# Start-up computation of the merged 7x7 by 1x1 filter weights on TensorE, with its PSUM banks, staging tile and semaphores

A Trainium2 kernel in raw Bass, reviewed for correctness before it was run.

## The reference

~~~python
import numpy as np
import jax
import jax.numpy as jnp
def _softmax(x, axis=-1):
    return jax.nn.softmax(x, axis=axis)
def _gelu(x):
    return jax.nn.gelu(x, approximate=True)
def _silu(x):
    return jax.nn.silu(x)
def _sigmoid(x):
    return jax.nn.sigmoid(x)
def _layernorm(x, axis=-1, eps=1e-5):
    m = jnp.mean(x, axis=axis, keepdims=True)
    v = jnp.var(x, axis=axis, keepdims=True)
    return (x - m) / jnp.sqrt(v + eps)
def _scatter_add(tgt, idx, src, axis=0):
    return tgt.at[idx].add(src)
def _segment_sum(src, seg, n):
    return jax.ops.segment_sum(src, seg, n)
kernel_name = 'mk_conv_seq_d2_conv_nchw256_8c8d96'
def setup_inputs(seed: int = 0):
    np.random.seed(seed)
    _w = jnp.asarray
    def _rec_inputs():
        import jax
        import jax.numpy as jnp
        _gk = jax.random.key(seed)
        x = -0.0002928 + 1 * jax.random.normal(jax.random.fold_in(_gk, 1), (4, 256, 64, 64), jnp.float32)
        return x
    x = _rec_inputs()
    def _L0_conv_setup():
        import jax, jax.numpy as jnp
        import numpy as np
        from jax import lax
        B, C, H, W = (4, 256, 64, 64)
        DN = ('NCHW', 'OIHW', 'NCHW')
        key = jax.random.key(seed)
        k1, k2, k3, k4, k5 = jax.random.split(key, 5)
        x = jax.random.normal(k1, (B, C, H, W), dtype=jnp.float32)
        w1 = jax.random.normal(k2, (128, C, 7, 7), dtype=jnp.float32) * 0.02
        b1 = jax.random.normal(k3, (128,), dtype=jnp.float32) * 0.02
        w2 = jax.random.normal(k4, (49, 128, 1, 1), dtype=jnp.float32) * 0.02
        b2 = jax.random.normal(k5, (49,), dtype=jnp.float32) * 0.02
        return {'x': x, 'w1': w1, 'b1': b1, 'w2': w2, 'b2': b2}
    _L0_conv_all = _L0_conv_setup()
    _L0_conv_in = {k: v for k, v in _L0_conv_all.items() if k in ('w1', 'b1', 'w2', 'b2', )}
    del _L0_conv_all
    def _L1_conv_setup():
        import jax, jax.numpy as jnp
        import numpy as np
        EPS = 1e-05
        def _conv(x, w, stride=1, pad=0):
            return jax.lax.conv_general_dilated(x, w, window_strides=(stride, stride), padding=[(pad, pad), (pad, pad)], dimension_numbers=('NCHW', 'OIHW', 'NCHW'))
        def _bn_train(x, gamma, beta):
            mean = x.mean(axis=(0, 2, 3), keepdims=True)
            var = x.var(axis=(0, 2, 3), keepdims=True)
            xn = (x - mean) * jax.lax.rsqrt(var + EPS)
            return gamma[None, :, None, None] * xn + beta[None, :, None, None]
        key = jax.random.key(seed)
        ks = jax.random.split(key, 4)
        N, Cin, H, W = (32, 256, 56, 56)
        mid = 64
        return {'x': jax.random.normal(ks[0], (N, Cin, H, W), jnp.float32), 'w1': jax.random.normal(ks[1], (mid, Cin, 1, 1), jnp.float32), 'g1': jnp.ones((mid,), jnp.float32), 'b1': jnp.zeros((mid,), jnp.float32), 'w2': jax.random.normal(ks[2], (mid, mid, 3, 3), jnp.float32), 'g2': jnp.ones((mid,), jnp.float32), 'b2': jnp.zeros((mid,), jnp.float32), 'w3': jax.random.normal(ks[3], (4 * mid, mid, 1, 1), jnp.float32), 'g3': jnp.ones((4 * mid,), jnp.float32), 'b3': jnp.zeros((4 * mid,), jnp.float32)}
    _L1_conv_all = _L1_conv_setup()
    _L1_conv_in = {k: v for k, v in _L1_conv_all.items() if k in ('w1', 'g1', 'b1', 'w2', 'g2', 'b2', 'w3', 'g3', 'b3', )}
    del _L1_conv_all
    return {
        "x": x,
        "L0_conv_w1": _L0_conv_in["w1"],
        "L0_conv_b1": _L0_conv_in["b1"],
        "L0_conv_w2": _L0_conv_in["w2"],
        "L0_conv_b2": _L0_conv_in["b2"],
        "L1_conv_w1": _L1_conv_in["w1"],
        "L1_conv_g1": _L1_conv_in["g1"],
        "L1_conv_b1": _L1_conv_in["b1"],
        "L1_conv_w2": _L1_conv_in["w2"],
        "L1_conv_g2": _L1_conv_in["g2"],
        "L1_conv_b2": _L1_conv_in["b2"],
        "L1_conv_w3": _L1_conv_in["w3"],
        "L1_conv_g3": _L1_conv_in["g3"],
        "L1_conv_b3": _L1_conv_in["b3"],
    }
def reference(x, L0_conv_w1, L0_conv_b1, L0_conv_w2, L0_conv_b2, L1_conv_w1, L1_conv_g1, L1_conv_b1, L1_conv_w2, L1_conv_g2, L1_conv_b2, L1_conv_w3, L1_conv_g3, L1_conv_b3):
    import jax
    import jax.numpy as jnp
    def _L0_conv_ref(x, w1, b1, w2, b2):
        import jax, jax.numpy as jnp
        import numpy as np
        from jax import lax
        B, C, H, W = (4, 256, 64, 64)
        DN = ('NCHW', 'OIHW', 'NCHW')
        k = lax.conv_general_dilated(x, w1, window_strides=(1, 1), padding=[(6, 6), (6, 6)], rhs_dilation=(2, 2), dimension_numbers=DN) + b1[None, :, None, None]
        k = lax.conv_general_dilated(k, w2, window_strides=(1, 1), padding=[(0, 0), (0, 0)], dimension_numbers=DN) + b2[None, :, None, None]
        attn = jax.nn.softmax(k, axis=1)
        xp = jnp.pad(x, ((0, 0), (0, 0), (6, 6), (6, 6)))
        shifts = jnp.stack([xp[:, :, 2 * u:2 * u + x.shape[2], 2 * v:2 * v + x.shape[3]] for u in range(7) for v in range(7)], axis=1)
        return jnp.einsum('bkchw,bkhw->bchw', shifts, attn)
    def _L1_conv_ref(x, w1, g1, b1, w2, g2, b2, w3, g3, b3):
        import jax, jax.numpy as jnp
        import numpy as np
        EPS = 1e-05
        def _conv(x, w, stride=1, pad=0):
            return jax.lax.conv_general_dilated(x, w, window_strides=(stride, stride), padding=[(pad, pad), (pad, pad)], dimension_numbers=('NCHW', 'OIHW', 'NCHW'))
        def _bn_train(x, gamma, beta):
            mean = x.mean(axis=(0, 2, 3), keepdims=True)
            var = x.var(axis=(0, 2, 3), keepdims=True)
            xn = (x - mean) * jax.lax.rsqrt(var + EPS)
            return gamma[None, :, None, None] * xn + beta[None, :, None, None]
        residual = x
        h = jax.nn.relu(_bn_train(_conv(x, w1, 1, 0), g1, b1))
        h = jax.nn.relu(_bn_train(_conv(h, w2, 1, 1), g2, b2))
        h = _bn_train(_conv(h, w3, 1, 0), g3, b3)
        return jax.nn.relu(h + residual)
    def _gn(v, G=32, eps=1e-5):
        B_, C_, H_, W_ = v.shape
        g = v.reshape(B_, G, C_ // G, H_, W_)
        m = jnp.mean(g, axis=(2, 3, 4), keepdims=True)
        s = jnp.var(g, axis=(2, 3, 4), keepdims=True)
        return ((g - m) / jnp.sqrt(s + eps)).reshape(v.shape)
    def _ln_c(v, eps=1e-6):
        m = jnp.mean(v, axis=1, keepdims=True)
        s = jnp.var(v, axis=1, keepdims=True)
        return (v - m) / jnp.sqrt(s + eps)
    def _ln_t(v, eps=1e-5):
        m = jnp.mean(v, axis=-1, keepdims=True)
        s = jnp.var(v, axis=-1, keepdims=True)
        return (v - m) / jnp.sqrt(s + eps)
    def _to_tokens(v):
        B_, C_, H_, W_ = v.shape
        return v.reshape(B_, C_, H_ * W_).transpose(0, 2, 1)
    def _from_tokens(t, like):
        B_, C_, H_, W_ = like.shape
        return t.transpose(0, 2, 1).reshape(B_, C_, H_, W_)
    x = _L0_conv_ref(x, L0_conv_w1, L0_conv_b1, L0_conv_w2, L0_conv_b2)
    x = _L1_conv_ref(x, L1_conv_w1, L1_conv_g1, L1_conv_b1, L1_conv_w2, L1_conv_g2, L1_conv_b2, L1_conv_w3, L1_conv_g3, L1_conv_b3)
    return x
_drawn_inputs = setup_inputs
def setup_inputs(seed=0):
    import zlib
    import numpy as np
    out = dict(_drawn_inputs(seed))
    spreads = {'L1_conv_g1': (1.0, 0.2),
     'L1_conv_b1': (0.0, 0.1),
     'L1_conv_g2': (1.0, 0.2),
     'L1_conv_b2': (0.0, 0.1),
     'L1_conv_g3': (1.0, 0.2),
     'L1_conv_b3': (0.0, 0.1)}
    factors = {'L0_conv_b1': 8.0}
    for name, (base, spread) in spreads.items():
        noise = np.random.default_rng([zlib.crc32(name.encode()), seed]).standard_normal(out[name].shape)
        drawn = base * np.exp(spread * noise) if base else spread * noise
        out[name] = jnp.asarray(drawn.astype(out[name].dtype))
    for name, factor in factors.items():
        out[name] = (out[name] * factor).astype(out[name].dtype)
    return out
~~~

## The kernel before

This version passed the check below.

Parts that the change does not touch are left out, as marked.

~~~python
from contextlib import ExitStack
import numpy as np
import concourse.bass as bass
from concourse import mybir
F32 = mybir.dt.float32
F32R = mybir.dt.float32r
ALU = mybir.AluOpType
ACT = mybir.ActivationFunctionType
AX_X = mybir.AxisListType.X
P = 128
B, C, H, W = 4, 256, 64, 64
CB = C // P
K = 7
KK = K * K
KP = KK - 1
MID0 = 128
SH, SW = H // 2, W // 2
SPX = SH * SW
HALF = SPX // 2
HR = SH // 2
PAD = K // 2
NT = SH // 4
MID1 = 64
STEPS = 4 * B
EPS = 1e-5
H2_DVE = 2
X1_SLOTS = 6
PAIRS = 2 * B
XC = W + 2 * PAD + 2
XLEN = SH * XC + 6
NF = K * KP
BANK = 10 * KP
JN = SW // 4 + 1
SIG = 4 * JN * 16
TWO, ONE, MINUS, HALF1, MHALF, ZERO, INF = range(7)
TAPS = {TWO: (0, 1), ONE: (2, 3), MINUS: (4, 5), HALF1: (6, 7), MHALF: (8, 9), ZERO: (10, 11), INF: (12,)}
NW = 13
DIRECT = {0: 10, 3: 12, 4: 11}
PART, WHOLE = 0, 1
SUMS = {3: [(PART, 0, 4.0, 2, 0), (PART, 1, 4.0, 3, 1), (WHOLE, 0, 2.0, 1, 0),
# ... lines 41 to 45 left out
WHOLES = [t[1] for v in (3, 6) for t in SUMS[v] if t[0] == WHOLE]
MADE = {3: len(SUMS[3]), 6: len(SUMS[3]) + len(SUMS[6])}
WHOLE_AT = [n + 1 for n, t in enumerate(SUMS[3] + SUMS[6]) if t[0] == WHOLE]
ORDER = [(TWO, 0), (ONE, 0), (MINUS, 0), (TWO, 1), (ONE, 1), (MINUS, 1), (HALF1, 0), (MHALF, 0), (HALF1, 1), (MHALF, 1),
         (ZERO, 0), (INF, 0), (ZERO, 1), (INF, 1)]
BANKS = {TWO: 0, ONE: 1, MINUS: 2, HALF1: 1, MHALF: 2, ZERO: 0, INF: 1}
CHUNKS = len(ORDER)
NCHUNK = PAIRS * CHUNKS
RING = 5
XBUFS = 3
XT_SLOTS = 6
TBUFS = 2
SLOTS = CHUNKS // 2
LAG = 3
DRAIN = STEPS - LAG
PXB = 12 * SW
TSTRIDE = PXB + 4
PXSTRIDE = 2 * NT * TSTRIDE - 4
BANDS = P * (PXSTRIDE + 4)
WIN = 10
def window(h, t):
    return max(4 * t - PAD, HR * h), min(4 * t + 4 + PAD, HR * h + HR)
TILES = [[t for t in range(NT) if window(h, t)[0] < window(h, t)[1]] for h in range(2)]
UNITS = [(h, t) for h in range(2) for t in TILES[h]]
def chunk_of(k):
    s, c = divmod(k, CHUNKS)
    return s, ORDER[c][0], ORDER[c][1]
def chunk_at(s, point, cb):
    return CHUNKS * s + ORDER.index((point, cb))
BY_POOL = (ONE, MINUS)
def signals(k):
    mine = chunk_of(k)[1] in BY_POOL
    return sum((chunk_of(i)[1] in BY_POOL) == mine for i in range(k + 1))
(C_ONE, C_SUM, C_DIFF, C_TWO), C_HALF, C_MHALF, C_ZERO, C_INF, COMBOS = range(4), 7, 11, 15, 16, 17
def build(nc, x, w1, b1, w2, b2, v1, g1, c1, v2, g2, c2, v3, g3, c3, out):
    bands = nc.dram_tensor("bands", (BANDS,), F32, kind="Internal").ap()
    x1_dram = nc.dram_tensor("x1_dram", (STEPS, CB, P, SPX), F32, kind="Internal").ap()
    y1_dram = nc.dram_tensor("y1_dram", (STEPS, MID1, SPX), F32, kind="Internal").ap()
    top = ExitStack()
    with top:
        def sem(name):
            return top.enter_context(nc.semaphore(name))
        def sb(stack, name, shape, dt=F32):
            return stack.enter_context(nc.sbuf_tensor(name, shape, dt))
        ps = top.enter_context(nc.psum_tensor("ps", [P, 8, 512], F32))
        psR = [ps[:, 0, :], ps[:, 1, :]]
        psXT, psB, psU = ps[:, 5, :], ps[:, 6, :], ps[:, 7, :]
        psW = [ps[:, 3, :], ps[:, 4, :], ps[:, 7, :], ps[:, 6, :]]
        ident = sb(top, "ident", [P, P])
        gavg = sb(top, "gavg", [P, P])
        stats1 = sb(top, "stats1", [MID1, 2 * STEPS, 6])
        bn = sb(top, "bn", [P, 8])
        l0 = ExitStack()
        w_hi = sb(l0, "w_hi", [P, CB, NW, NF], F32R)
        w_lo = sb(l0, "w_lo", [P, CB, NW, NF], F32R)
        ring = sb(l0, "ring", [P, RING, 2, SIG], F32R)
        xbuf = sb(l0, "xbuf", [P, XBUFS, XLEN])
        pairs2 = sb(l0, "pairs2", [P, 4 * 8 * JN * 4])
        whole = sb(l0, "whole", [P, TBUFS, SIG])
        l0r = ExitStack()
        v1pack = sb(l0r, "v1pack", [P, CB, P], F32R)
        bias = sb(l0r, "bias", [P, BANK])
        wide = sb(l0r, "wide", [P, 4, 4, K * SW])
        up = sb(l0r, "up", [P, 4, 3 * KP])
        dn = sb(l0r, "dn", [P, 4, 3 * KP])
        edge = sb(l0r, "edge", [P, 8])
        inside = sb(l0r, "inside", [P, 4, K])
        smx = sb(l0r, "smx", [P, 3, 16])
        w2T = sb(l0r, "w2T", [P, KP])
        l0a = ExitStack()
        w1raw = sb(l0a, "w1raw", [P, CB, P, KK])
        wf = sb(l0a, "wf", [P, K, NF])
        wpart = sb(l0a, "wpart", [P, 2, NF])
        wsum = sb(l0a, "wsum", [P, 3, NF])
        w2raw = sb(l0a, "w2raw", [KK, P])
        v1raw = sb(l0a, "v1raw", [MID1, C])
        b1s = sb(l0a, "b1s", [P, 1])
        b1bc = sb(l0a, "b1bc", [P, P])
        ones = sb(l0a, "ones", [1, P])
        b2row = sb(l0a, "b2row", [1, KP])
        b2raw = sb(l0a, "b2raw", [1, KK])
        l0a.close()
        l0b = ExitStack()
        xq = sb(l0b, "xq", [P, 2, CB, 8, W])
        xT_hi = sb(l0b, "xT_hi", [P, XT_SLOTS, C], F32R)
        xT_lo = sb(l0b, "xT_lo", [P, XT_SLOTS, C], F32R)
        band_hi = sb(l0b, "band_hi", [P, 4, WIN, SW], F32R)
        band_lo = sb(l0b, "band_lo", [P, 4, WIN, SW], F32R)
        x1 = sb(l0b, "x1", [P, CB, HALF])
        x1_hi = sb(l0b, "x1_hi", [P, CB, HALF], F32R)
        x1_lo = sb(l0b, "x1_lo", [P, CB, HALF], F32R)
        y1 = sb(l0b, "y1", [MID1, 2, HALF])
        logit = sb(l0b, "logit", [P, 4, BANK])
        me = sb(l0b, "me", [P, BANK])
        mo = sb(l0b, "mo", [P, BANK])
        probs = sb(l0b, "probs", [P, 4, 4, KK])
        raw = sb(l0b, "raw", [P, NT, PXB])
        l0b.close()
        l0r.close()
        l0.close()
        l1 = ExitStack()
        y = sb(l1, "y", [P, 8, SPX])
        v2_hi = sb(l1, "v2_hi", [P, 6, P], F32R)
        v2_lo = sb(l1, "v2_lo", [P, 6, P], F32R)
        v3_hi = sb(l1, "v3_hi", [P, 2, C], F32R)
        v3_lo = sb(l1, "v3_lo", [P, 2, C], F32R)
        v3raw = sb(l1, "v3raw", [P, CB, 2, MID1])
        v2raw = sb(l1, "v2raw", [MID1, 2, MID1 * 9])
        stats = sb(l1, "stats", [P, 16, 6])
        mv = sb(l1, "mv", [P, 16])
        scale = sb(l1, "scale", [P, 4])
        shift = sb(l1, "shift", [P, 4])
        l0d = ExitStack()
        xq2 = sb(l0d, "xq2", [P, 4, CB, 8, W])
        xT2_hi = sb(l0d, "xT2_hi", [P, NT, C], F32R)
        xT2_lo = sb(l0d, "xT2_lo", [P, NT, C], F32R)
        band2_hi = sb(l0d, "band2_hi", [P, NT, WIN, SW], F32R)
        band2_lo = sb(l0d, "band2_lo", [P, NT, WIN, SW], F32R)
        x1_2 = sb(l0d, "x1_2", [P, CB, HALF])
        x1_2_hi = sb(l0d, "x1_2_hi", [P, CB, HALF], F32R)
        x1_2_lo = sb(l0d, "x1_2_lo", [P, CB, HALF], F32R)
        y1_2 = sb(l0d, "y1_2", [MID1, 2, HALF])
        l0d.close()
        h2s = ExitStack()
        h2_hi = sb(h2s, "h2_hi", [P, 8, SPX], F32R)
        h2_lo = sb(h2s, "h2_lo", [P, 8, SPX], F32R)
        stats3 = sb(h2s, "stats3", [P, CB, 32, 6])
        h2s.close()
        h1_hi = sb(l1, "h1_hi", [P, B, 2, SH + 1, SW + 2], F32R)
        h1_lo = sb(l1, "h1_lo", [P, B, 2, SH + 1, SW + 2], F32R)
        x1in = sb(l1, "x1in", [P, X1_SLOTS, 4, SPX])
        l1.close()
        outs = [y[:, 4 * k:4 * k + 4, :].rearrange("p i e -> p (i e)").rearrange("p (r c) -> p r c", c=W) for k in range(2)]
        zeroed, consts, masked = sem("zeroed"), sem("consts"), sem("masked")
        small_loaded, bn_loaded, w1_loaded = sem("small_loaded"), sem("bn_loaded"), [sem("w1_loaded0"), sem("w1_loaded1")]
        bands_zero, edge_done = sem("bands_zero"), sem("edge_done")
        prep_pe, prep_dve = sem("prep_pe"), sem("prep_dve")
        weff_done, whi_done, wf_done, wlo_done = sem("weff_done"), sem("whi_done"), sem("wf_done"), sem("wlo_done")
        v1_hi_done, v1_lo_done = sem("v1_hi_done"), sem("v1_lo_done")
        wmade, wsum_hi_done, wsum_lo_done = sem("wmade"), sem("wsum_hi_done"), sem("wsum_lo_done")
        x_loaded = [sem(f"x_loaded{i}") for i in range(XBUFS)]
        pads_done, a_done, b_done, c_done = sem("pads_done"), sem("a_done"), sem("b_done"), sem("c_done")
        sig_dve, sig_pool, sig_step = sem("sig_dve"), sem("sig_pool"), sem("sig_step")
        sig_hi_done, sig_lo_done, chunk_done = sem("sig_hi_done"), sem("sig_lo_done"), sem("chunk_done")
        comb_done, spilled, add_done = sem("comb_done"), sem("spilled"), sem("add_done")
        max_done, sub_done, exp_done = sem("max_done"), sem("sub_done"), sem("exp_done")
        norm_done, probs_done = sem("norm_done"), sem("probs_done")
        scattered, raw_loaded = sem("scattered"), [sem("raw_loaded0"), sem("raw_loaded1")]
        bt_done, band_hi_done, band_lo_done = sem("bt_done"), sem("band_hi_done"), sem("band_lo_done")
        xq_loaded = [sem("xq_loaded0"), sem("xq_loaded1")]
        xq2_loaded = [sem(f"xq2_loaded{i}") for i in range(4)]
        xt_done, xT_hi_done, xT_lo_done = sem("xt_done"), sem("xT_hi_done"), sem("xT_lo_done")
        unit_done, x1_hi_done, x1_done, x1_lo_done = sem("unit_done"), sem("x1_hi_done"), sem("x1_done"), sem("x1_lo_done")
        y_done, yhalf_done, y1_done = sem("y_done"), sem("yhalf_done"), sem("y1_done")
        y1_stat = sem("y1_stat")
        x1_stored, y1_stored = [sem("x1_stored0"), sem("x1_stored1")], [sem("y1_stored0"), sem("y1_stored1")]
        v_loaded = sem("v_loaded")
        y_loaded, borders, corners, vt_done, v_hi_done, v_lo_done = sem("y_loaded"), sem("borders"), sem("corners"), sem("vt_done"), sem("v_hi_done"), sem("v_lo_done")
        bn_dve, bn_pe, bn_act = sem("bn_dve"), sem("bn_pe"), sem("bn_act")
        relu1, h1_hi_done, h1_lo_done = sem("relu1"), sem("h1_hi_done"), sem("h1_lo_done")
        relu2, h2_hi_done, h2_lo_done, h2_lo_pool = sem("relu2"), sem("h2_hi_done"), sem("h2_lo_done"), sem("h2_lo_pool")
        c2_done, c2_copied, c2_stat = sem("c2_done"), sem("c2_copied"), sem("c2_stat")
        c3_done, c3_stat = sem("c3_done"), sem("c3_stat")
        f_done, f_added, f_out = sem("f_done"), sem("f_added"), sem("f_out")
        x1_back = [sem(f"x1_back{k}") for k in range(X1_SLOTS)]
# ... lines 211 to 235 left out
        def last_unit(t):
            return max(i for i, (h, tt) in enumerate(UNITS) if tt == t)
        def band_cols(t):
            return (P if t == 0 else SW), (2 * P if t == NT - 1 else 3 * P - SW)
# ... lines 240 to 279 left out
        def psX(g, h):
            return [ps[:, 0, :], ps[:, 1, :]] if second(g, h) else [ps[:, 3, :], ps[:, 4, :]]
        def x1_of(g, h):
            return (x1_2, x1_2_hi, x1_2_lo) if second(g, h) else (x1, x1_hi, x1_lo)
# ... lines 284 to 312 left out
        take("proj", STEPS - 1, 1)
        turn_of = {t[0:3]: n for n, t in enumerate(turns)}
        def turn_bank(kind, g, i):
            return ps[:, turns[turn_of[kind, g, i]][3], :]
        def take_bank(eng, kind, g, i):
            n = turn_of[kind, g, i]
# ... lines 319 to 349 left out
        def _(sp):
# ... lines 351 to 363 left out
            sp.dma_start(b2raw[:, :], b2.rearrange("(a k) -> a k", a=1)).then_inc(small_loaded, 16)
            for kb in range(CB):
                sp.dma_start(w1raw[:, kb, :, :].rearrange("p c t -> p (c t)"),
                             w1[:, kb * P:(kb + 1) * P, :, :].rearrange("o c u v -> o (c u v)")
                             ).then_inc(w1_loaded[kb], 16)
                if kb == 0:
                    for i in range(CB):
                        load_x(i)
# ... lines 372 to 378 left out
            for g in range(2):
                for i, t in enumerate((g1, c1, g2, c2)):
                    sp.dma_start(bn[64 * g:64 * g + 64, i:i + 1], t.rearrange("(p a) -> p a", a=1)).then_inc(bn_loaded, 16)
            for i, t in enumerate((g3, c3)):
                for cb in range(CB):
                    sp.dma_start(bn[:, 4 + 2 * i + cb:5 + 2 * i + cb],
# ... lines 385 to 404 left out
            def spill(s, first):
# ... lines 406 to 408 left out
                cols = slice(1, 3) if first == 1 else slice(0, 4, 3)
                sp.dma_start(up[0:P - 2, cols, :], logit[2:P, cols, 0:3 * KP]).then_inc(spilled, 16)
                sp.dma_start(dn[2:P, cols, :], logit[0:P - 2, cols, BANK - 3 * KP:BANK]).then_inc(spilled, 16)
            def scatter(s):
                sp.wait_ge(probs_done, s + 1)
# ... lines 414 to 437 left out
            def load_y(i):
                n, a, b = i // 4, (i // 2) % 2, i % 2
                sp.wait_ge(y1_stored[i % 2], 16 * (i // 2 + 1))
                sp.dma_start(y[64 * a:64 * a + 64, 2 * n + b, :], y1_dram[i]).then_inc(y_loaded, 16)
            def half(q):
                conv, first, image, tail, coming, soft = schedule(q)
                if soft is not None:
# ... lines 445 to 470 left out
            for q in range(2 * PAIRS):
                half(q)
            spill(PAIRS - 1, 0)
            load_v()
# ... lines 475 to 511 left out
        def _(pool):
            for t in (ident[:, :], gavg[:, :], up[:, :, :], dn[:, :, :], smx[:, :, :]):
                pool.memset(t, 0.0).then_inc(consts, 1)
            for t in (ones[:, :], inside[:, :, :]):
# ... lines 516 to 520 left out
            pool.wait_ge(consts, 11)
            puts = [(ident[:, :], 1.0, 0), (gavg[:, :], 0.5, 0), (gavg[:, :], 0.5, 64), (gavg[:, :], 0.5, -64)]
            for i, (t, value, off) in enumerate(puts):
                if i:
                    pool.wait_ge(masked, i)
# ... lines 526 to 598 left out
            pool.wait_ge(y1_stat, 2 * STEPS)
            for i, (a, e) in enumerate(((1, 0), (0, SH))):
                if i:
                    pool.wait_ge(borders, 2)
                for t in (h1_hi, h1_lo):
                    pool.memset(t[64 * a:64 * a + 64, :, :, e, 1:SW + 1].bitcast(F32), 0.0).then_inc(borders, 1)
            pool.wait_ge(borders, 4)
            for t in (h1_hi, h1_lo):
                for e in (0, SW + 1):
                    pool.memset(t[:, :, :, :, e:e + 1].bitcast(F32), 0.0).then_inc(borders, 1)
            for i in range(H2_DVE, 8):
                pool.wait_ge(h2_hi_done, i + 1)
                pool.tensor_tensor(h2_lo[:, i, :], y[:, i, :], h2_hi[:, i, :].bitcast(F32), ALU.subtract
                                   ).then_inc(h2_lo_pool, 1)
        @block.scalar
        def _(act):
            def copy(dst, src):
                return act.activation(dst, src, ACT.Copy)
            act.wait_ge(prep_pe, 3)
            for kb in range(CB):
                copy(v1pack[:, kb, 0:MID1], psXT[:, kb * MID1:(kb + 1) * MID1]).then_inc(v1_hi_done, 1)
            act.wait_ge(consts, 11)
            def sig_hi(k):
                made(act, k)
                if k >= RING:
                    act.wait_ge(chunk_done, k - RING + 1)
                copy(split(k, 0), positions(whole[:, k % TBUFS, :], 0, 2)).then_inc(sig_hi_done, 1)
            def whole_hi(i):
                cb, j = divmod(i, len(WHOLES))
                act.wait_ge(wmade, MADE[6] * cb + WHOLE_AT[j])
                copy(w_hi[:, cb, WHOLES[j], :], wsum[:, i % 3, :]).then_inc(wsum_hi_done, 1)
            for i in range(CB * K):
                cb, v = divmod(i, K)
                act.wait_ge(weff_done, i + 1)
                if v in DIRECT:
                    copy(w_hi[:, cb, DIRECT[v], :], psW[i % 4][:, 0:NF]).then_inc(whi_done, 1)
                if cb:
                    act.wait_ge(wmade, MADE[3] if v <= 3 else MADE[6])
                copy(wf[:, v, :], psW[i % 4][:, 0:NF]).then_inc(wf_done, 1)
                if 1 <= i <= RING - 3:
                    sig_hi(i - 1)
                if v in (4, 5):
                    for j in range(3 * (v - 4), min(3 * (v - 3), 5)):
                        whole_hi(len(WHOLES) * cb + j)
                if (cb, v) == (0, 4):
                    sig_hi(RING - 3)
                if (cb, v) == (1, 5):
                    sig_hi(3)
                if v == 6:
                    for j in range(5, 10):
                        whole_hi(len(WHOLES) * cb + j)
            def x_hi(g, h):
                act.wait_ge(unit_done, len(UNITS) * g + (5 if h == 0 else 10))
                if before_half(g, h):
                    act.wait_ge(y_done, before_half(g, h))
                for cb in range(CB):
                    copy(x1_of(g, h)[1][:, cb, :], psX(g, h)[cb]).then_inc(x1_hi_done, 1)
            def x_out(g, h):
                if g > DRAIN:
                    act.wait_ge(x1_stored[h], 16 * g)
                elif h == 1 and g < DRAIN:
# ... lines 660 to 662 left out
                for cb in range(CB):
                    if late(g, h):
                        act.wait_ge(x1_lo_done, 4 * g + 2 * h + cb + 1)
                    copy(x1_of(g, h)[0][:, cb, :], psX(g, h)[cb]).then_inc(x1_done, 1)
                act.wait_ge(x1_done, 4 * g + 2 * h + 2)
                act.dma_start(x1_dram[g][:, :, h * HALF:(h + 1) * HALF].rearrange("b p e -> p b e"),
                              x1_of(g, h)[0][:, :, :]).then_inc(x1_stored[h], 16)
            def xT(g, pt):
                act.wait_ge(xt_done, 4 * g + pt + 1)
                wait_xT(act, g, pt)
                copy(xT_pair(g, pt)[0], turn_bank("x", g, pt).rearrange("p (t c) -> p t c", c=C)).then_inc(xT_hi_done, 1)
            def bandhi(g, t):
                act.wait_ge(bt_done, NT * g + t + 1)
                wait_slot(act, g, t)
                lo, hi = band_cols(t)
                copy(by_fours(band_at(g, t)[0][:, band_rows(t), :]), window_of(turn_bank("band", g, t)[:, lo:hi])).then_inc(band_hi_done, 1)
            def yhalf(g, h):
                act.wait_ge(y_done, 2 * g + h + 1)
                if g > DRAIN:
                    act.wait_ge(y1_stored[g % 2], 16 * (g // 2))
                elif 0 < g < DRAIN:
                    act.wait_ge(y1_stored[(g - 1) % 2], 16 * ((g + 1) // 2))
                copy(y1_of(g)[:, h, :], turn_bank("proj", g, h)[MID1:P, :]).then_inc(yhalf_done, 1)
            def exponentials(s):
                act.wait_ge(sub_done, s + 1)
                act.activation(probs[:, :, :, 0], smx[:, 1, :].rearrange("p (w r) -> p w r", r=4), ACT.Exp, scale=-1.0).then_inc(exp_done, 1)
                act.activation(probs[:, :, :, 1:KK], probs[:, :, :, 1:KK], ACT.Exp).then_inc(exp_done, 1)
            def half(q):
                conv, first, image, tail, coming, soft = schedule(q)
                for part in range(2 * SLOTS):
# ... lines 693 to 742 left out
            def prepare():
                act.wait_ge(corners, 4)
                act.wait_ge(vt_done, 2)
                for a in range(2):
                    rows = slice(64 * a, 64 * a + 64)
                    for dst, ty in v2_blocks(v2_hi)[3 * a:3 * a + 3]:
                        copy(dst, v2_of(rows, ty)).then_inc(v_hi_done, 1)
                    copy(v3_hi[rows, a, :], psR[1][rows, C:2 * C]).then_inc(v_hi_done, 1)
            for q in range(2 * PAIRS):
                half(q)
            for g in range(DRAIN, STEPS):
                drain(g)
# ... lines 755 to 765 left out
            for i in range(8):
# ... lines 767 to 771 left out
                for a in range(2):
                    copy(h1_part(h1_hi, i, a), y_part(i, a)).then_inc(h1_hi_done, 1)
            act.wait_ge(h1_lo_done, 16)
            for k in range(16):
                act.wait_ge(c2_done, k + 1)
                copy(y[:, k // 2, (k % 2) * HALF:(k % 2 + 1) * HALF], ps[:, k % 8, :]).then_inc(c2_copied, 1)
            root(2, BN2_ROOT)
            act.wait_ge(bn_dve, BN2_END)
            for i in range(8):
# ... lines 781 to 783 left out
                act.wait_ge(relu2, i + 1)
                copy(h2_hi[:, i, :], y[:, i, :]).then_inc(h2_hi_done, 1)
            root(3, BN3_ROOT)
            act.wait_ge(bn_dve, BN3_END)
            for u in range(8):
                cb = u % 2
                for k in range(8):
                    h, a, b = k // 4, (k // 2) % 2, k % 2
                    act.wait_ge(f_added, 8 * u + k + 1)
                    if u >= 2 and k % 4 == 0:
                        act.wait_ge(out_stored[u % 2], 16 * (2 * (u // 2 - 1) + 2))
                    act.activation(outs[u % 2][:, 32 * h + a:32 * h + 32:2, b::2],
                                   x1in[:, u % X1_SLOTS, 2 * a + b, h * HALF:(h + 1) * HALF].rearrange("p (r c) -> p r c", c=SW),
                                   ACT.Relu, bias=shift[:, 2 + cb:3 + cb]).then_inc(f_out, 1)
        @block.tensor
        def _(pe):
            def mm3(dst, l_hi, l_lo, r_hi_, r_lo_, first, last, **kw):
                pe.matmul(dst, l_hi, r_hi_, start=first, stop=False, **kw)
                pe.matmul(dst, l_hi, r_lo_, start=False, stop=False, **kw)
                return pe.matmul(dst, l_lo, r_hi_, start=False, stop=last, **kw)
            pe.wait_ge(masked, 4)
            pe.wait_ge(small_loaded, 64)
            pe.transpose(psU[:, 0:KK], w2raw[:, :], ident[0:KK, 0:KK]).then_inc(prep_pe, 1)
            for kb in range(CB):
                pe.transpose(psXT[:, kb * MID1:(kb + 1) * MID1], v1raw[:, kb * P:(kb + 1) * P],
                             ident[0:MID1, 0:MID1]).then_inc(prep_pe, 1)
            pe.wait_ge(prep_dve, 3)
            pe.matmul(psB[:, 0:KP], b1bc[:, :], w2T[:, :], start=True, stop=False)
            pe.matmul(psB[:, 0:KP], ones[:, :], b2row[:, :], start=False, stop=True).then_inc(prep_pe, 1)
            for i in range(CB * K):
                kb, v = divmod(i, K)
                if v == 0:
                    pe.wait_ge(w1_loaded[kb], 16)
                if i == 3:
                    pe.wait_ge(prep_dve, 4)
                if i >= 4:
                    pe.wait_ge(wf_done, i - 3)
                    if (i - 4) % K in DIRECT:
                        pe.wait_ge(wlo_done, len(DIRECT) * ((i - 4) // K) + sorted(DIRECT).index((i - 4) % K) + 1)
                for p in range(K):
                    mm = pe.matmul(psW[i % 4][:, p * KP:(p + 1) * KP], w1raw[:, kb, :, (K - 1 - p) * K + v], w2T[:, :],
                                   start=True, stop=True)
                mm.then_inc(weff_done, 1)
            def conv_part(k, part):
                s, point, cb = chunk_of(k)
                taps = TAPS[point]
                if part == 0:
                    if k in (0, 3):
                        pe.wait_ge(wlo_done, len(DIRECT) * (cb + 1))
                        pe.wait_ge(wsum_hi_done, len(WHOLES) * (cb + 1))
                        pe.wait_ge(wsum_lo_done, len(WHOLES) * (cb + 1))
                    pe.wait_ge(sig_lo_done, k + 1)
                    if cb == 0:
                        if point in (TWO, ONE, MINUS):
                            if s:
                                pe.wait_ge(comb_done, comb(s - 1, {TWO: C_ZERO, ONE: C_INF, MINUS: C_ZERO - 1}[point]))
                        else:
                            pe.wait_ge(comb_done, comb(s, {HALF1: C_ONE, MHALF: C_DIFF, ZERO: C_HALF - 1, INF: C_MHALF - 1}[point]))
                todo = [(q, rho) for q in range(len(taps)) for rho in range(4)]
                cut = len(todo) // 2
                for q, rho in todo[:cut] if part == 0 else todo[cut:]:
                    at = 16 * (JN * rho + q)
                    hi, lo = (ring[:, k % RING, i, at:at + P] for i in range(2))
                    w = taps[q]
                    mm = mm3(ps[:, BANKS[point], KP * rho:KP * rho + NF], hi, lo, w_hi[:, cb, w, :], w_lo[:, cb, w, :],
                             (cb, q, rho) == (0, 0, 0), (cb, q, rho) == (CB - 1, len(taps) - 1, 3), skip_group_check=True)
                if part == 1:
                    mm.then_inc(chunk_done, 1)
            def band_T(g, t):
                pe.wait_ge(raw_loaded[0], 16 * (g + 1))
                if t >= 3:
                    pe.wait_ge(raw_loaded[1], 16 * (g + 1))
                bank = take_bank(pe, "band", g, t)
                for i in range(3):
                    tile = t - 1 + i
                    if 0 <= tile < NT:
                        src = raw[:, tile, (2 - i) * P:(3 - i) * P]
                        mm = pe.transpose(bank[:, i * P:(i + 1) * P], src, ident[:, :])
                mm.then_inc(bt_done, 1)
            def x_T(g, pt):
                if g > DRAIN:
# ... lines 865 to 869 left out
                for t in range(2):
                    for kb in range(CB):
                        mm = pe.transpose(bank[:, t * C + kb * P:t * C + (kb + 1) * P],
                                          src[:, kb, 4 * t:4 * t + 4, g % 2::2], ident[:, :])
                mm.then_inc(xt_done, 1)
            def unit(g, i):
                h, t = UNITS[i]
# ... lines 877 to 889 left out
                for cb in range(CB):
                    cols = slice(cb * P, (cb + 1) * P)
                    mm = mm3(psX(g, h)[cb][:, (lo - HR * h) * SW:(hi - HR * h) * SW],
                             xs[0][:, t % 2, cols], xs[1][:, t % 2, cols], bands_of[0][:, win, :], bands_of[1][:, win, :],
                             first, t == TILES[h][-1], skip_group_check=True)
                mm.then_inc(unit_done, 1)
            def proj(g, h):
                bank = take_bank(pe, "proj", g, h)
                for cb in range(CB):
                    pe.wait_ge(x1_hi_done, 4 * g + 2 * h + cb + 1)
                    pe.wait_ge(x1_lo_done, 4 * g + 2 * h + cb + 1)
                    for j, r in enumerate(x1_of(g, h)[1:3]):
                        mm = pe.matmul(bank, v1pack[:, cb, :], r[:, cb, :],
                                       start=(cb == 0 and j == 0), stop=(cb == CB - 1 and j == 1))
                mm.then_inc(y_done, 1)
            def half(q):
                conv, first, image, tail, coming, soft = schedule(q)
                for part in range(2 * SLOTS + 1):
# ... lines 908 to 960 left out
            def prepare():
# ... lines 962 to 964 left out
                for k in range(2):
                    for t in range(6 - 3 * k):
                        mm = pe.transpose(psR[k][:, t * MID1:(t + 1) * MID1], v2raw[:, :, 6 * k + t::9],
                                          ident[0:MID1, 0:MID1])
                    if k == 1:
                        for cb in range(CB):
                            mm = pe.transpose(psR[1][:, C + cb * P:C + (cb + 1) * P], v3raw[:, cb, :, :], ident[:, :])
                    mm.then_inc(vt_done, 1)
            for q in range(2 * PAIRS):
                half(q)
            for g in range(DRAIN, STEPS):
                drain(g)
            proj(STEPS - 1, 1)
            def average(k, col):
                pe.wait_ge(bn_dve, k)
                pe.matmul(ps[:, 7, 0:1], gavg[:, :], mv[:, col:col + 1], start=True, stop=True).then_inc(bn_pe, 1)
            pe.wait_ge(bn_dve, BN1_STAT)
            pe.matmul(ps[:, 7, 0:2], gavg[0:MID1, :], mv[0:MID1, 0:2], start=True, stop=True).then_inc(bn_pe, 1)
            pe.wait_ge(v_lo_done, 8)
            pe.wait_ge(v_hi_done, 8)
            pe.wait_ge(borders, 8)
            for k in range(16):
# ... lines 987 to 989 left out
                taps = sorted(range(6), key=lambda t: (b + t % 3 - 1) % 2)
                for i, t in enumerate(taps):
                    xb = b + t % 3 - 1
                    if k % 4 == 0:
                        pe.wait_ge(h1_lo_done, 4 * n1 + 2 * (xb % 2) + 2)
                    r0, c0 = HR * h + t // 3, 1 + xb // 2
                    src = n1, xb % 2, slice(r0, r0 + HR), slice(c0, c0 + SW)
                    mm = mm3(ps[:, k % 8, :], v2_hi[:, t, :], v2_lo[:, t, :],
                             h1_hi[:, src[0], src[1], src[2], src[3]], h1_lo[:, src[0], src[1], src[2], src[3]],
                             i == 0, i == 5)
                mm.then_inc(c2_done, 1)
            average(BN2_MEAN, 0)
            average(BN2_VAR, 4)
            def last(k, cb, a, sub, h):
                return mm3(ps[:, k % 8, :], v3_hi[:, a, cb * P:(cb + 1) * P], v3_lo[:, a, cb * P:(cb + 1) * P],
                           h2_hi[:, sub, h * HALF:(h + 1) * HALF], h2_lo[:, sub, h * HALF:(h + 1) * HALF], True, True)
            for k in range(64):
                sub, a, h, cb = k // 8, (k // 4) % 2, (k // 2) % 2, k % 2
# ... lines 1008 to 1023 left out
        def _(dve):
# ... lines 1025 to 1027 left out
            dve.wait_ge(masked, 4)
            for i, cols in enumerate((ident[:, 14::16], ident[:, 0::16], ident[:, 0:16], ident[:, P - 16:P],
                                      ident[:, 15::16], ident[:, 1::16])):
                dve.tensor_reduce(edge[:, i:i + 1], cols, AX_X, ALU.add).then_inc(edge_done, 1)
            dve.wait_ge(edge_done, 6)
# ... lines 1033 to 1044 left out
            dve.wait_ge(prep_pe, 1)
            minus(b2row[:, :], b2raw[:, 1:KK], b2raw[:, 0:1].to_broadcast([1, KP])).then_inc(prep_dve, 1)
            dve.tensor_copy(edge[:, 6:7], psU[:, 0:1]).then_inc(edge_done, 1)
            dve.wait_ge(edge_done, 15)
            minus(w2T[:, :], psU[:, 1:KK], edge[:, 6:7].to_broadcast([P, KP])).then_inc(prep_dve, 1)
            dve.wait_ge(v1_hi_done, 2)
            for kb in range(CB):
                minus(v1pack[:, kb, MID1:P], psXT[:, kb * MID1:(kb + 1) * MID1],
                      v1pack[:, kb, 0:MID1].bitcast(F32)).then_inc(v1_lo_done, 1)
            dve.wait_ge(prep_pe, 4)
            dve.tensor_copy(bias[:, 3 * KP:7 * KP].rearrange("p (r k) -> p r k", k=KP),
                            psB[:, 0:KP].unsqueeze(1).to_broadcast([P, 4, KP])).then_inc(prep_dve, 1)
            counted = [0]
            def filter_op(out, factor, a, b):
# ... lines 1059 to 1111 left out
            for i in range(CB * K):
                cb, v = divmod(i, K)
                if v in DIRECT:
                    w = DIRECT[v]
                    dve.wait_ge(whi_done, len(DIRECT) * cb + sorted(DIRECT).index(v) + 1)
                    dve.wait_ge(wf_done, i + 1)
                    minus(w_lo[:, cb, w, :], psW[i % 4][:, 0:NF], w_hi[:, cb, w, :].bitcast(F32)).then_inc(wlo_done, 1)
                if v in (3, 6):
                    filters(cb, v)
# ... lines 1121 to 1128 left out
            def bank(i):
                return ps[:, i, 0:BANK]
            def combine(s, i):
                point = (ONE, MINUS, MINUS, TWO, TWO, TWO, TWO, HALF1, HALF1, HALF1, HALF1, MHALF, MHALF, MHALF, MHALF, ZERO, INF)[i]
# ... lines 1133 to 1152 left out
            def softmax_top(s):
                dve.wait_ge(spilled, 64 * (s + 1))
                dve.wait_ge(comb_done, COMBOS * (s + 1))
                for i, (t, r0) in enumerate(((up, 4), (dn, 3))):
                    part = logit[:, :, r0 * KP:(r0 + 3) * KP]
                    if i:
                        dve.wait_ge(add_done, 2 * s + 1)
                    dve.scalar_tensor_tensor(out=part, in0=t[:, :, :], scalar=edge[:, i:i + 1], in1=part,
                                             op0=ALU.mult, op1=ALU.add).then_inc(add_done, 1)
                dve.wait_ge(add_done, 2 * s + 2)
                lg = logit[:, :, 3 * KP:7 * KP].rearrange("p w (r k) -> p w r k", k=KP)
                both = smx[:, 0:3:2, :].rearrange("p z m -> p m z")
                m = smx[:, 1, :].rearrange("p (w r) -> p w r", r=4)
# ... lines 1166 to 1168 left out
                dve.wait_ge(max_done, 2 * s + 2)
                minus(probs[:, :, :, 1:KK], lg, m.unsqueeze(3).to_broadcast([P, 4, 4, KP])).then_inc(sub_done, 1)
            def softmax_end(s):
                dve.wait_ge(exp_done, 2 * s + 2)
# ... lines 1173 to 1205 left out
            def y_out(g, h):
# ... lines 1207 to 1209 left out
                dve.bn_stats(stats1[:, 2 * g + h, :], y1_of(g)[:, h, :]).then_inc(y1_stat, 1)
            def half(q):
                conv, first, image, tail, coming, soft = schedule(q)
                combos = ({10: (C_ONE,), 12: (C_SUM, C_DIFF)} if q % 2 == 0 else
# ... lines 1214 to 1281 left out
            for q in range(2 * PAIRS):
                half(q)
            for g in range(DRAIN, STEPS):
                drain(g)
# ... lines 1286 to 1333 left out
            for k in range(64):
                dve.wait_ge(c3_done, k + 1)
                dve.bn_stats(stats3[:, k % 2, k // 2, :], ps[:, k % 8, :]).then_inc(c3_stat, 1)
            dve.wait_ge(c3_stat, 64)
            for cb in range(CB):
# ... lines 1339 to 1352 left out
_INS = ["x", "L0_conv_w1", "L0_conv_b1", "L0_conv_w2", "L0_conv_b2", "L1_conv_w1", "L1_conv_g1", "L1_conv_b1",
        "L1_conv_w2", "L1_conv_g2", "L1_conv_b2", "L1_conv_w3", "L1_conv_g3", "L1_conv_b3"]
def kernel(**inputs):
# ... lines 1356 to 1359 left out
    for name in _INS:
        a = np.ascontiguousarray(inputs[name])
        arrays[f"in_{name}"] = a
        args.append(nc.dram_tensor(f"in_{name}", a.shape, mybir.dt.from_np(a.dtype), kind="ExternalInput").ap())
    args.append(nc.dram_tensor("out_0", (B, C, H, W), F32, kind="ExternalOutput").ap())
# ... lines 1365 to 1368 left out
~~~

## The change

The merged filter taps were built by matmuls that loaded a new strided slice of `w1raw` as stationary operand for every tap and streamed only 48 columns of `w2T`. The new version keeps `w2T` stationary and streams `w1raw` in two wide matmuls per kernel column, giving the transposed taps in PSUM. ScalarE copies them into `weffT`, and TensorE transposes each tap back into `psW` in the layout the rest of the kernel expects. The wide matmuls alternate between two pairs of PSUM banks (`psT`) and run one trip ahead of the transposes.

~~~diff
--- before.py
+++ after.py
@@ -90,8 +90,9 @@
         ps = top.enter_context(nc.psum_tensor("ps", [P, 8, 512], F32))
         psR = [ps[:, 0, :], ps[:, 1, :]]
         psXT, psB, psU = ps[:, 5, :], ps[:, 6, :], ps[:, 7, :]
         psW = [ps[:, 3, :], ps[:, 4, :], ps[:, 7, :], ps[:, 6, :]]
+        psT = [ps[:, 0, :], ps[:, 1, :], ps[:, 2, :], ps[:, 5, :]]
         ident = sb(top, "ident", [P, P])
         gavg = sb(top, "gavg", [P, P])
         stats1 = sb(top, "stats1", [MID1, 2 * STEPS, 6])
         bn = sb(top, "bn", [P, 8])
@@ -123,8 +124,9 @@
         b1bc = sb(l0a, "b1bc", [P, P])
         ones = sb(l0a, "ones", [1, P])
         b2row = sb(l0a, "b2row", [1, KP])
         b2raw = sb(l0a, "b2raw", [1, KK])
+        weffT = sb(l0a, "weffT", [KP, K, P])
         l0a.close()
         l0b = ExitStack()
         xq = sb(l0b, "xq", [P, 2, CB, 8, W])
         xT_hi = sb(l0b, "xT_hi", [P, XT_SLOTS, C], F32R)
@@ -179,8 +181,9 @@
         zeroed, consts, masked = sem("zeroed"), sem("consts"), sem("masked")
         small_loaded, bn_loaded, w1_loaded = sem("small_loaded"), sem("bn_loaded"), [sem("w1_loaded0"), sem("w1_loaded1")]
         bands_zero, edge_done = sem("bands_zero"), sem("edge_done")
         prep_pe, prep_dve = sem("prep_pe"), sem("prep_dve")
+        weffT_ps, weffT_done = sem("weffT_ps"), sem("weffT_done")
         weff_done, whi_done, wf_done, wlo_done = sem("weff_done"), sem("whi_done"), sem("wf_done"), sem("wlo_done")
         v1_hi_done, v1_lo_done = sem("v1_hi_done"), sem("v1_lo_done")
         wmade, wsum_hi_done, wsum_lo_done = sem("wmade"), sem("wsum_hi_done"), sem("wsum_lo_done")
         x_loaded = [sem(f"x_loaded{i}") for i in range(XBUFS)]
@@ -626,10 +629,20 @@
             def whole_hi(i):
                 cb, j = divmod(i, len(WHOLES))
                 act.wait_ge(wmade, MADE[6] * cb + WHOLE_AT[j])
                 copy(w_hi[:, cb, WHOLES[j], :], wsum[:, i % 3, :]).then_inc(wsum_hi_done, 1)
+            def weffT_out(i):
+                for half, (p0, p1) in enumerate(((0, 4), (4, K))):
+                    act.wait_ge(weffT_ps, 2 * i + half + 1)
+                    if i and half == 0:
+                        act.wait_ge(weff_done, i)
+                    copy(weffT[:, p0:p1, :].rearrange("p t c -> p (t c)"), psT[2 * (i % 2) + half][0:KP, 0:(p1 - p0) * P]
+                         ).then_inc(weffT_done, 1)
+            weffT_out(0)
             for i in range(CB * K):
                 cb, v = divmod(i, K)
+                if i + 1 < CB * K:
+                    weffT_out(i + 1)
                 act.wait_ge(weff_done, i + 1)
                 if v in DIRECT:
                     copy(w_hi[:, cb, DIRECT[v], :], psW[i % 4][:, 0:NF]).then_inc(whi_done, 1)
                 if cb:
@@ -809,22 +822,34 @@
                              ident[0:MID1, 0:MID1]).then_inc(prep_pe, 1)
             pe.wait_ge(prep_dve, 3)
             pe.matmul(psB[:, 0:KP], b1bc[:, :], w2T[:, :], start=True, stop=False)
             pe.matmul(psB[:, 0:KP], ones[:, :], b2row[:, :], start=False, stop=True).then_inc(prep_pe, 1)
-            for i in range(CB * K):
+            def weff_T(i):
                 kb, v = divmod(i, K)
                 if v == 0:
                     pe.wait_ge(w1_loaded[kb], 16)
+                if i >= 2:
+                    pe.wait_ge(weffT_done, 2 * i - 2)
+                for half, (u0, u1) in enumerate(((0, 4), (4, K))):
+                    pe.matmul(psT[2 * (i % 2) + half][0:KP, 0:(u1 - u0) * P], w2T[:, :],
+                              w1raw[:, kb, :, u0 * K + v:(u1 - 1) * K + v + 1:K].rearrange("p c u -> p u c"),
+                              start=True, stop=True).then_inc(weffT_ps, 1)
+            def weff(i):
                 if i == 3:
                     pe.wait_ge(prep_dve, 4)
                 if i >= 4:
                     pe.wait_ge(wf_done, i - 3)
                     if (i - 4) % K in DIRECT:
                         pe.wait_ge(wlo_done, len(DIRECT) * ((i - 4) // K) + sorted(DIRECT).index((i - 4) % K) + 1)
+                pe.wait_ge(weffT_done, 2 * i + 2)
                 for p in range(K):
-                    mm = pe.matmul(psW[i % 4][:, p * KP:(p + 1) * KP], w1raw[:, kb, :, (K - 1 - p) * K + v], w2T[:, :],
-                                   start=True, stop=True)
+                    mm = pe.transpose(psW[i % 4][:, p * KP:(p + 1) * KP], weffT[:, K - 1 - p, :], ident[0:KP, 0:KP])
                 mm.then_inc(weff_done, 1)
+            for i in range(CB * K):
+                weff_T(i)
+                if i:
+                    weff(i - 1)
+            weff(CB * K - 1)
             def conv_part(k, part):
                 s, point, cb = chunk_of(k)
                 taps = TAPS[point]
                 if part == 0:
~~~

## The check

The check is the build for the chip, then a run in the instruction-level simulator with its race detector on. The run must end, and the outputs must be finite and agree with the reference within bounds. The ways it can end:

A. it passes
B. a data race: two accesses to the same memory (SBUF, PSUM or DRAM) that nothing orders, a PSUM bank conflict among them
C. a semaphore race: a wait that different increments can meet, or an increment or clear that is not ordered with a wait and can change what the wait sees
D. deadlock or hang: instructions wait on each other for ever, whether the build finds the cycle, the simulator stops, or the run times out
E. NaN or inf turns up in an output or on the way
F. wrong values: finite, but they differ from the reference by more than the check allows
G. a read of memory that was never written or still holds another tile's data, or an access out of bounds
H. the build refuses the kernel: no space, an operand or instruction that the hardware rules do not allow, or a check of the builder such as low-precision accumulation
I. the chip stops the program with an error

## The review, before the run

**Banks of `psT` against their earlier users.** The list is banks 0, 1, 2 and 5. Banks 0 to 2 have no start-up user in the code shown: `psR` belongs to `prepare()` and the conv accumulators come later. Bank 5 is also `psXT`, which does have one.

- PE transposes `v1raw` into `psXT[:, 0:128]` and raises `prep_pe` to 3.
- ScalarE then reads it with `copy(v1pack[:, kb, 0:MID1], psXT[...])`.
- VectorE waits for `v1_hi_done` 2 and reads it again in `minus(v1pack[:, kb, MID1:P], psXT[...], ...)`.

The first new writer of bank 5 is `weff_T(1)`, half 1, through `psT[2 * 1 + 1]`. It writes partitions 0:48 and columns 0:384, which overlap the columns both engines read.

PE's waits up to that matmul are `masked` 4, `small_loaded` 64, `prep_dve` 3 and `w1_loaded[0]` 16. The guard `if i >= 2` skips `weffT_done` for i = 1.

- `prep_dve` 3 is signalled by the `w2T` subtraction. In VectorE's program that comes before the wait on `v1_hi_done` and before the `psXT` reads, so it covers neither reader.
- `w1_loaded[0]` is an SP load whose visible code depends on neither reader.
- `prep_dve` 4 comes from the bias copy, after the `v1_lo` reads, and would close this. PE waits for it only in `weff(3)`, after `weff_T(1)` to `weff_T(4)` have been issued. That wait was placed for bank 6 (`psB`), which the old loop first reused at i = 3.

No PE wait names `v1_hi_done` or `v1_lo_done`. The 3.2 MB load of `w1` probably makes the write late in time, but that is timing and not an edge. Nothing orders PE's write of bank 5 with ScalarE's and VectorE's reads. It is also the same bank and the same quadrants, a collision case on the Trainium skill's PSUM page.

**`psT` in steady state.** `weff_T(i)` waits for `weffT_done` 2i-2, which is both copies of trip i-2 from the same bank pair. Safe.

**`weffT`, single buffer.** `weffT_out(i)` waits for `weff_done` i, so the transposes of trip i-1 have ended. `weff(i)` waits for `weffT_done` 2i+2, so both halves are written. Safe.

**`psW`.** The `wf_done`, `wlo_done` and i = 3 waits are kept. Bank 7 (`psU`) is covered by `prep_dve` 3.

**Deadlock.** PE runs T(0), T(1), weff(0), T(2), weff(1), and so on. ScalarE's `weffT_out(i + 1)` needs `weff_done` i+1, which the same trip waits for anyway, and `weffT_ps` up to 2i+4, from T(i+1), issued before `weff(i)`. T(7) needs `w1_loaded[1]` one step earlier than before, which is only a load. Both new semaphores end at 28, and `weff(13)` waits for 28. No cycle.

**After the loop.** `weff(13)` waits for all `psT` reads, so conv use of banks 0 to 2 and turn use of bank 5 follow safely.

**Space and aliasing.** `weffT` takes 3584 bytes per partition and brings `l0a` to about 72.9 kB, below the roughly 74.0 kB of `l0b`. It aliases `raw`, which is loaded only after the conv and softmax that follow the last transpose.

**Shapes and layout.** The slice `u0 * K + v:(u1 - 1) * K + v + 1:K` picks u0 to u1-1 and ends at 49 at most. Outputs are 512 and 384 fp32 columns, one bank each. A flat output with a 3-D moving operand already occurs in `unit`. Slot u holds row u, and `weffT[:, K - 1 - p, :]` matches the old tap `(K - 1 - p) * K + v`. The transpose with `ident[0:KP, 0:KP]` has the form already used for `w2raw`.

**Numerics.** Still fp32 products over the same 128 channels, followed by a copy and a transpose.

**Least trust:** the first write of bank 5, in `weff_T(1)`.

A 9%, B 84%, C 1%, D 2%, E 0.5%, F 1.5%, G 0.5%, H 1%, I 0.5%

Forecast: B

## The result

The version failed with a data race.

~~~text
PsumBankConflict: PSUM bank conflict (core 0): PE WRITE(ps) and the earlier Activation READ(ps) both use PSUM bank 5, partitions 0-31, and nothing orders them: the earlier instruction is Activation instruction #2 and engine PE is only synchronized with Activation instructions through #0. Two engines may not access one 2048-byte PSUM bank within the same 32-partition quadrant at the same time, reads included and whether or not their bytes overlap (here partitions 0-127 on Activation and 0-47 on PE): the bank is one single-ported RAM per partition and the hardware does not arbitrate. On trn2 the NEFF runs to completion and NRT reports TRAINIUM_NC_ERROR_TYPE_PSUM_COLLISION (NRT_EXEC_COMPLETED_WITH_ERR, code 1004), a colliding read can return corrupted data and a colliding Activation or DVE write is mostly dropped; measured for every pairing of a PE write, an Activation read or write and a DVE read or write in one block, clean across quadrants and across banks. Order the two with a semaphore wait, or put them on different banks. (neuron-cc's scheduler fences such pairs, in a pass concourse does not run; Tile serializes the accesses to each PSUM bank.)
Prior Instruction I-1161 : ACT Activation out=[dt.float32r@v1pack_set+128:[[256, 128], [1, 64]]] in=[dt.float32@ps_set+2624:[[4096, 128], [1, 64]], 0, 1, 0] func=ActivationFunctionType.Copy  update:S[v1_hi_done]++1
Current Instruction I-2895 :  PE Matmult out=[dt.float32@ps_set+2560:[[4096, 48], [1, 384]]] in=[dt.float32@w1raw_set+29:[[12544, 128], [7, 3], [49, 128]], dt.float32@w2T_set:[[48, 128], [1, 48]]] start_tensor_calc=True stop_tensor_calc=True tile_size=(128, 64) tile_position=(0, 0)  update:S[weffT_ps]++1
~~~

## The repair

A later version passed the same check. Against the failing version:

~~~diff
--- before.py
+++ after.py
@@ -821,18 +821,20 @@
                 pe.transpose(psXT[:, kb * MID1:(kb + 1) * MID1], v1raw[:, kb * P:(kb + 1) * P],
                              ident[0:MID1, 0:MID1]).then_inc(prep_pe, 1)
             pe.wait_ge(prep_dve, 3)
             pe.matmul(psB[:, 0:KP], b1bc[:, :], w2T[:, :], start=True, stop=False)
             pe.matmul(psB[:, 0:KP], ones[:, :], b2row[:, :], start=False, stop=True).then_inc(prep_pe, 1)
             def weff_T(i):
                 kb, v = divmod(i, K)
                 if v == 0:
                     pe.wait_ge(w1_loaded[kb], 16)
+                if i == 1:
+                    pe.wait_ge(v1_lo_done, 2)
                 if i >= 2:
                     pe.wait_ge(weffT_done, 2 * i - 2)
                 for half, (u0, u1) in enumerate(((0, 4), (4, K))):
                     pe.matmul(psT[2 * (i % 2) + half][0:KP, 0:(u1 - u0) * P], w2T[:, :],
                               w1raw[:, kb, :, u0 * K + v:(u1 - 1) * K + v + 1:K].rearrange("p c u -> p u c"),
                               start=True, stop=True).then_inc(weffT_ps, 1)
             def weff(i):
                 if i == 3:
                     pe.wait_ge(prep_dve, 4)
~~~

## Why

**The fault.** The change adds four banks for the wide matmuls: `psT = [ps[:, 0, :], ps[:, 1, :], ps[:, 2, :], ps[:, 5, :]]`. Bank 5 already holds `psXT`, the transposed `v1raw`. In the old loop the taps went only to `psW`, which is banks 3, 4, 7 and 6, so the start-up loop never wrote bank 5 and needed no wait for its readers.

`psXT` has two readers. ScalarE runs `copy(v1pack[:, kb, 0:MID1], psXT[:, kb * MID1:(kb + 1) * MID1]).then_inc(v1_hi_done, 1)`. VectorE waits for `v1_hi_done` 2 and reads the same columns in the `minus` that raises `v1_lo_done`.

**The colliding instructions.** The message's operands identify them:

- The PE matmul writes `ps_set+2560`, and 2560 is 5 × 512, the start of bank 5. Its moving operand starts at `w1raw_set+29` with 3 steps of 7. Since 29 = 4 × 7 + 1, that is `u0` = 4, `v` = 1, `kb` = 0: the second half of `weff_T(1)`, the first write of bank 5 by the added code.
- The ScalarE read is at `ps_set+2624`, 64 columns into bank 5, and its output is at `v1pack_set+128`. That is the `kb` = 1 copy.

**Why nothing orders them.** Before that matmul PE's visible waits are `masked` 4, `small_loaded` 64, `prep_dve` 3 and `w1_loaded[0]` 16.

- `prep_dve` 3 is raised by the `w2T` subtraction, which stands in VectorE's program before `dve.wait_ge(v1_hi_done, 2)`. It says nothing about the copies.
- `w1_loaded[0]` reports an SP load.
- The guard `if i >= 2` skips `weffT_done` for i = 1.
- `prep_dve` 4, raised after the `v1_lo_done` subtractions, would have helped. PE waits for it only in `weff(3)`, which is issued after `weff_T(4)`.

The copies use partitions 0-127 and the matmul 0-47, so they share quadrants of one bank. The checker reports the first, partitions 0-31.

**The repair.** It adds two lines to `weff_T`: `if i == 1:` and `pe.wait_ge(v1_lo_done, 2)`. Nothing else differs.

In the code shown `v1_lo_done` is raised twice, once per `kb`, so 2 means both VectorE reads have ended. VectorE started them only after `v1_hi_done` reached 2, so both ScalarE reads have ended too. One wait therefore covers both readers.

Trip 0 uses banks 0 and 1 and needs no such wait. Trips 3, 5 and later odd ones come after trip 1 in PE's program.

No cycle appears. The copies and subtractions depend on `prep_pe` counts that PE has signalled before the loop, and the repaired version passed. The wait supplies the missing edge, so it cures the fault and does not merely silence the check.

**What stays open.** The run stopped at the PE matmul and named the earlier ScalarE read. By the code the VectorE reads of bank 5 were just as unordered, but no report names them. Waiting only for `v1_hi_done` 2 would, by reading, leave that second pair open (not run). The message does not say whether the accesses overlapped in simulated time; it says that nothing orders them. It also does not explain what the number #0 means.

## On a chip

Yes, if the two accesses overlap: the Trainium skill's PSUM page measured a PE write against a ScalarE read in one bank and quadrant as a `PSUM_COLLISION` error, with the run ending in status 1004 and colliding reads mostly returning wrong data, and the tool's message gives the same error and status and says that a colliding read can return corrupted data. A matmul that landed before the copy would also overwrite the `v1` columns on partitions 0-47, since it writes columns 0:384 there and the copy reads 64:128; this follows from the code. How often the engines meet is not shown; the wait for the `w1` load may usually delay the matmul past the copies.

## The review in hindsight

The review was right and named the exact pair. The deciding step was to list the earlier user of each bank in `psT`, find "Bank 5 is also `psXT`, which does have one", and then set every PE wait before `weff_T(1)` against the two readers.

It placed `prep_dve` 3 in VectorE's program order, ahead of the wait on `v1_hi_done`, instead of taking any `prep_dve` wait as cover. It also saw that `prep_dve` 4 comes too late in the new order, since `weff(3)` follows `weff_T(4)`. It refused to count the long `w1` load as an ordering, and the tool agreed.

It named VectorE as a second unordered reader, which the message does not show but the repair's wait on `v1_lo_done` covers. No flaw in the argument shows in the run.

## What to carry to other kernels

When a change gives a PSUM bank a new writer, list every earlier reader and writer of that bank on another engine, under all the bank's names, and find for each one a semaphore wait in the writer's program before its first write. A wait that sits later in that program, or a long load that makes the write late, is not an order. Where one reader starts only after all of another's reads have been signalled, a single wait for the last reader's full count can cover both, as `v1_lo_done` 2 does here. Compare by bank and 32-partition quadrant, since the PSUM page of the Trainium skill counts a collision there even on disjoint columns.
